# A change to a kernel

A Trainium2 kernel in raw Bass. Each change is traced through the code before it is run; then its result is given, and at the end why.

## The inputs

From the reference program:

~~~python
kernel_name = 'mk_adj_ffn_d2_adj_r2_b4b8c9'
~~~

The reference program's inputs, by name, type and shape:

~~~text
x: float32 [4096, 256]
adj: float32 [4096, 4096]
L0_gnn_W: float32 [256, 256]
L0_gnn_b: float32 [256]
L0_ffn_Wg: float32 [256, 8]
L0_ffn_bg: float32 [8]
L0_ffn_W1: float32 [8, 256, 1024]
L0_ffn_b1: float32 [8, 1024]
L0_ffn_W2: float32 [8, 1024, 256]
L0_ffn_b2: float32 [8, 256]
L1_gnn_W: float32 [256, 256]
L1_gnn_b: float32 [256]
~~~

## The kernel

This version passes the check below. Parts that the changes do not touch are left out, as marked.

~~~python
import concourse.bass as bass
from concourse import mybir
P = 128
T = 4096
NT = T // P
D = 256
DC = D // P
F = 1024
FC = F // P
E = 8
G = 8
NG = NT // G
SWEEP = 1024
NS = T // SWEEP
OT = SWEEP // P
JU = 4
NJG = NT // JU
SLOT = 256
# ... lines 19 to 21 left out
BLOCKS = 2 * MAX_PAIRS * SR
WS = 64.0
YS = 256.0
EPS = 1e-5
F32 = mybir.dt.float32
F16 = mybir.dt.float16
I32 = mybir.dt.int32
U8 = mybir.dt.uint8
# ... lines 30 to 32 left out
ds = bass.ds
UNITS = 2 * E * DC
W2_UNIT0 = E * DC
STAGES = 4
class Steps:
    def __init__(self, eng, sem, base=0):
        self.eng, self.sem, self.base, self.n = eng, sem, base, 0
    def did(self, ins):
        ins.then_inc(self.sem, 1)
        self.n += 1
    def wait(self):
        self.eng.wait_ge(self.sem, self.base + self.n)
    def link(self, ins):
        self.did(ins)
        self.wait()
def program(nc, x, adjT, W0, b0, Wg, bg, W1, b1t, W2, b2, WL, bL, identity, upper, out):
    adj8 = nc.dram_tensor("adj8", [NS, P, NT, SWEEP], U8, kind="Internal").ap()
    ln_rows = nc.dram_tensor("ln_rows", [T + P, 2 * D], F16, kind="Internal").ap()
    x_rows = nc.dram_tensor("x_rows", [T + P, D], F32, kind="Internal").ap()
    end = nc.sbuf_usable_end - 32
    bottom = -(-nc.sbuf_base // 64) * 64
    X_AT = (end - NT * D * 4) // 64 * 64
    W_AT = X_AT + NT * D * 4 - UNITS * 2 * 1024 * 2
    size = {F32: 4, F16: 2, I32: 4, U8: 1}
    class Region:
        def __init__(self, at, top):
            self.at, self.top = at, top
        def __call__(self, name, shape, dt):
            n = size[dt]
            for k in shape[1:]:
                n *= k
            t = nc.alloc_sbuf_tensor_at(name, shape, dt, offset=self.at)
            self.at += -(-n // 64) * 64
            assert self.at <= self.top, (name, self.at, self.top)
            return t
    keep = Region(bottom, W_AT)
    ident = keep("ident", [P, P], F32)
    ident16 = keep("ident16", [P, P], F16)
    before = keep("before", [P, P], F32)
    ones = keep("ones", [P, P], F32)
    zeros16 = keep("zeros16", [P, P], F16)
    b0_all = keep("b0_all", [P, D], F32)
    bL_all = keep("bL_all", [P, D], F32)
    bg_all = keep("bg_all", [P, E], F32)
    w0s = keep("w0s", [P, 2, DC, D], F16)
# ... lines 78 to 84 stand in the diff
    ve = keep("ve", [P, G], F32)
    std = keep("std", [P, G], F32)
    rstd = keep("rstd", [P, G], F32)
    nt1 = keep("nt1", [P, G], F32)
    nt2 = keep("nt2", [P, G], F32)
    degp = keep("degp", [P, NS, NT], F32)
    rdeg = keep("rdeg", [P, NT], F32)
    dinv = keep("dinv", [P, NT], F32)
    tokens = keep("tokens", [P, BLOCKS + 2 * SR], I32)
    gates = keep("gates", [P, BLOCKS], F32)
    table = keep("table", [P, 64], I32)
    xn = keep("xn", [P, 2, D], F32)
    WORK_AT = keep.at
# ... lines 98 to 106 stand in the diff
        if name not in sems:
            sems[name] = nc.alloc_semaphore(name)
        return sems[name]
    def norm_stats(v, st, tile, tag, turn):
        st.did(v.memset(carry[:, 0:1], 0.0))
        for b in range(G):
            st.did(v.bn_stats(stats[:, b, :], tile(b)))
        st.wait()
# ... lines 115 to 117 left out
        st.wait()
        v.tensor_scalar(ve[:, :], mv[:, :, 1], EPS, None, ALU.add).then_inc(sem(tag + "var_ready"), 1)
# ... lines 120 to 126 left out
    NORM_STEPS = 2 * G + 8
    V_NORM3 = NORM_STEPS + G + 28
    def norm_root(a, tag, turn):
        a.wait_ge(sem(tag + "var_ready"), turn + 1)
        a.activation(std[:, :], ve[:, :], ACT.Sqrt).then_inc(sem(tag + "std_ready"), 1)
    def transpose_tile(pe, src, dst):
        for c in range(DC):
            last = pe.transpose(dst[:, c * P:(c + 1) * P], src[:, c * P:(c + 1) * P], ident[:, :])
        return last
    def product(pe, dst, hi, lo, w):
        k = 0
        for c in range(DC):
            for left, right in ((hi, 0), (lo, 0), (hi, 1)):
# ... lines 140 to 157 stand in the diff
              (wg_sb[:, :, :], Wg.rearrange("(c p) n -> p c n", p=P)),
# ... lines 159 to 192 stand in the diff
            v.sem_inc(sem("adj_h_ready"), JU)
# ... lines 194 to 293 stand in the diff
            pe.sem_inc(sem("xT_ps_ready"), 2)
            pe.sem_inc(sem("hid_ps_ready"), 2)
# ... lines 296 to 337 stand in the diff
    second = w("second", [P, NT, E], F32)
    both = w("both", [P, NT, E], F32)
    rev = w("rev", [P, E], F32)
# ... lines 341 to 348 left out
    cnt = w("cnt", [P, NT], F32)
# ... lines 350 to 358 left out
    spare_i = w("spare_i", [P, 1], I32)
    spare = w("spare", [P, 1], F32)
# ... lines 361 to 367 stand in the diff
        return ap.unsqueeze(1).broadcast_to([P, NT, E])
    def over_experts(ap):
        return ap.unsqueeze(2).broadcast_to([P, NT, E])
# ... lines 371 to 380 stand in the diff
                            dst = dst.rearrange("p (f d) -> p f d", d=D)
                            src = src.rearrange("a p f d -> p (a f) d")
                        else:
                            src = src.rearrange("a p f -> p (a f)")
                        sp.dma_start(dst, src).then_inc(sem(f"unit_loaded{b}"), 16)
            for g in range(NG):
                mine_v = lambda rows: rows[g * G * P:(g + 1) * G * P, :].rearrange("(n p) d -> p n d", p=P)
                sp.wait_ge(sem("gn_ready"), 2 + (g + 1) * G)
# ... lines 389 to 419 stand in the diff
            st.link(v.tensor_tensor(col[3][:, :], dinv[:, :], dinv[:, :], ALU.mult))
            st.link(v.tensor_tensor(col[2][:, :], col[3][:, :], col[1][:, :], ALU.mult))
            st.link(v.tensor_scalar(col[3][:, :], col[2][:, :], -0.5, 1.5, ALU.mult, ALU.add))
# ... lines 423 to 425 left out
            per = NORM_STEPS
            with v.Fori(0, NG) as g:
                n = g * G
                st = Steps(v, sem("v_norm1"), g * per)
                v.wait_ge(sem("x1_ready"), n + G)
# ... lines 431 to 438 left out
                                        mv[:, k, 0:1], rstd[:, k:k + 1], ALU.subtract, ALU.mult).then_inc(sem("gn_ready"), 1)
# ... lines 440 to 504 left out
            with v.Fori(0, NT // 2) as h:
                for i in range(4):
# ... lines 507 to 510 left out
                    for k, factor in enumerate((number, wt[i % 2])):
                        last = v.tensor_scalar(blk_hot[i][:, k, :], count[:, 0:BLOCKS], blk[:, i % 2, ds(n, 1)],
                                               factor[:, ds(n, 1)], ALU.is_equal, ALU.mult)
                    last.then_inc(sem("blk_hot_ready"), 1)
# ... lines 515 to 523 left out
            st.did(v.tensor_copy(gates[:, :], pb[5][:, BLOCKS:2 * BLOCKS]))
            st.link(v.tensor_scalar(lack[:, :], pb[5][:, 0:BLOCKS], 0.0, spare[:, 0:1], ALU.is_equal, ALU.mult))
            st.link(v.tensor_tensor(lack[:, :], pb[5][:, 0:BLOCKS], lack[:, :], ALU.add))
# ... lines 527 to 539 stand in the diff
            a.sem_inc(sem("gT_ready"), 2)
            a.wait_ge(sem("cnt_ready"), 1)
            a.activation(col[2][:, :], col[1][:, :], ACT.Sqrt).then_inc(sem("cnt_root"), 1)
# ... lines 543 to 549 stand in the diff
                if g + 1 < NG:
                    means(g + 1)
                norm_root(a, "n1_", g)
                for k in range(G + 1):
                    if k < G:
                        a.wait_ge(sem("gn_ready"), n + k + 1 + 2)
                        a.copy(rows16[:, n + k, 0:D], xn[:, k % 2, :]).then_inc(sem("rows_hi_ready"), 1)
                    if k >= 1:
# ... lines 558 to 560 left out
                        a.copy(gT[:, q % 2, :], pb[q % 2][:, 0:D]).then_inc(sem("gT_ready"), 1)
# ... lines 562 to 575 stand in the diff
            pe.sem_inc(sem("gates_used"), 2)
            with pe.Fori(0, NG) as g:
                n = g * G
                for k in range(G + 1):
                    if k < G:
                        pe.wait_ge(sem("gn_ready"), n + k + 1 + 2)
                        pe.wait_ge(sem("gT_ready"), n + k + 1)
                        transpose_tile(pe, xn[:, k % 2, :], pb[k % 2]).then_inc(sem("gT_ps_ready"), 1)
                    if k >= 1:
                        q = k - 1
                        pe.wait_ge(sem("gT_ready"), n + q + 1 + 2)
                        for c in range(DC):
                            last = pe.matmul(pb[2][:, ds((n + q) * E, E)], gT[:, q % 2, c * P:(c + 1) * P], wg_sb[:, c, :],
# ... lines 589 to 599 left out
            with pe.Fori(0, NT // 2) as h:
                for i in range(4):
# ... lines 602 to 604 left out
                    pe.matmul(pb[5][:, 0:2 * BLOCKS], row_hot[i][:, :], blk_hot[i][:, :, :].rearrange("p k a -> p (k a)"),
                              start=False, stop=False, skip_group_check=True).then_inc(sem("inverse_used"), 1)
# ... lines 607 to 610 left out
    act_h = [w(f"act_h{i}", [P, 2, FC, SLOT], F16) for i in range(2)]
    y = [w(f"y{i}", [P, SR, D], F32) for i in range(2)]
    FQ = FC // 2
# ... lines 614 to 621 stand in the diff
            pool.sem_inc(sem("token_ready"), 1)
            pairs = pool.value_load(table[0:1, PAIRS_AT:PAIRS_AT + 1], min_val=1, max_val=MAX_PAIRS)
            def gather(s, i):
                pool.tensor_copy(token[i][:, :], tokens[:, ds(s * SR, SR)]).then_inc(sem("token_ready"), 1)
                pool.wait_ge(sem("token_ready"), s + 2)
                pool.sem_inc(sem("waited"), 1)
# ... lines 628 to 642 left out
                    pool.sem_inc(sem("waited"), 1)
# ... lines 644 to 647 left out
                        pool.sem_inc(sem("waited"), 1)
# ... lines 649 to 653 left out
        def _(pe):
# ... lines 655 to 657 left out
            def transposes(i):
                dst = pb[i][:, :].bitcast(F16).rearrange("p (h c n) -> p h c n", h=2, c=DC)
                for h in range(2):
                    for c in range(DC):
                        for r in range(SR):
                            last = pe.transpose(dst[:, h, c, r * P:(r + 1) * P],
                                                rows[i][:, r, h * D + c * P:h * D + (c + 1) * P], ident16[:, :])
                last.then_inc(sem("rT_ps_ready"), 1)
            pe.wait_ge(sem("rows_loaded0"), 16 * SR)
            transposes(0)
            with pe.Fori(0, pairs) as pr:
                for i in range(2):
# ... lines 670 to 672 left out
                    for q in range(FQ):
                        pe.wait_ge(sem("act_f_ready"), s * FQ + q + 1)
                        for k in range(2):
                            f = 2 * q + k
                            m = 0
# ... lines 678 to 684 stand in the diff
                    pe.wait_ge(sem(f"rows_loaded{1 - i}"), (pr + i) * (16 * SR) + 16 * SR)
# ... lines 686 to 688 left out
                    for q in range(FQ):
                        pe.wait_ge(sem("act_h_ready"), s * FQ + q + 1 + FQ)
                        for k in range(2):
                            f = 2 * q + k
                            for ah, wh in ((0, 0), (0, 1), (1, 0)):
                                for r in range(SR):
                                    last = pe.matmul(pb[6 + r][:, 0:D], act_h[i][:, ah, f, r * P:(r + 1) * P],
# ... lines 696 to 700 left out
        def _(a):
            a.sem_inc(sem("act_f_ready"), FQ)
            pairs = a.value_load(table[0:1, PAIRS_AT:PAIRS_AT + 1], min_val=1, max_val=MAX_PAIRS)
            with a.Fori(0, pairs) as pr:
                for i in range(2):
                    s = pr * 2 + i
                    e = a.value_load(table[0:1, ds(s, 1)], min_val=0, max_val=E - 1)
                    for q in range(FQ):
                        a.wait_ge(sem("act_ps_ready"), s * FQ + q + 1)
                        a.wait_ge(sem("act_h_ready"), s * FQ + q + 1)
                        for k in range(2):
                            last = a.activation(act_f[q][:, k, :], pb[2 + q][:, k * SLOT:(k + 1) * SLOT], ACT.Gelu,
                                                bias=b1_sb[:, ds(e * FC + (2 * q + k), 1)], scale=1.0 / WS)
                        last.then_inc(sem("act_f_ready"), 1)
        @block.vector
        def _(v):
            v.sem_inc(sem("rT_ready"), 1)
            v.sem_inc(sem("act_h_ready"), FQ)
            v.sem_inc(sem("y_taken"), 2)
            v.sem_inc(sem("y_scaled"), SR)
            pairs = v.value_load(table[0:1, PAIRS_AT:PAIRS_AT + 1], min_val=1, max_val=MAX_PAIRS)
# ... lines 722 to 727 stand in the diff
                for i in range(2):
                    s = pr * 2 + i
                    e = v.value_load(table[0:1, ds(s, 1)], min_val=0, max_val=E - 1)
                    v.wait_ge(sem("y_ps_ready"), s + 1)
                    for q in range(FQ):
                        v.wait_ge(sem("act_f_ready"), s * FQ + q + 1 + FQ)
                        hi = act_h[i][:, 0, 2 * q:2 * q + 2, :]
                        v.tensor_copy(hi, act_f[q][:, :, :]).then_inc(sem("act_hi_ready"), 1)
                        v.wait_ge(sem("act_hi_ready"), s * FQ + q + 1)
# ... lines 737 to 742 left out
                    for r in range(SR):
                        last = v.scalar_tensor_tensor(out=y_f[:, r, :], in0=pb[6 + r][:, 0:D], scalar=1.0 / WS,
# ... lines 745 to 755 left out
    AFTER_FEAT = w.at
    scale = nc.alloc_sbuf_tensor_at("scale", [P, G], F32, offset=AFTER_FEAT)
# ... lines 758 to 761 left out
        def _(sp):
            for g in range(NG):
                sp.dma_start(x_sb[:, g * G:(g + 1) * G, :], x_rows[g * G * P:(g + 1) * G * P, :].rearrange("(n p) d -> p n d", p=P)
                             ).then_inc(sem("x2_loaded"), 16)
                sp.wait_ge(sem("x2_loaded"), g * 16 + 16)
# ... lines 767 to 791 left out
        def _(a):
            a.sem_inc(sem("own_ready"), 2)
            with a.Fori(0, NG) as g:
                n = g * G
                norm_root(a, "n2_", g)
                for k in range(G):
                    a.wait_ge(sem("scaled_ready"), n + k + 1)
                    a.mul(feat[:, ds(n + k, 1), 0, :].rearrange("p a d -> p (a d)"), shift_f[:, k % 2, :], YS
                          ).then_inc(sem("feat_hi_ready"), 1)
                    a.activation(own[:, ds(n + k, 1), :].rearrange("p a d -> p (a d)"), shift_f[:, k % 2, :], ACT.Copy,
                                 scale=dinv[:, ds(n + k, 1)]).then_inc(sem("own_ready"), 1)
# ... lines 803 to 834 left out
    mine = lambda s: pb[4 * (s % 2):4 * (s % 2) + 4]
    other = lambda s: pb[4 * ((s + 1) % 2):4 * ((s + 1) % 2) + 4]
    with nc.Block() as block:
        @block.sync
        def _(sp):
            with sp.Fori(0, NS) as s:
                with sp.Fori(0, NJG // 2) as jp:
                    for i in range(2):
                        sp.wait_ge(sem("flags_ready"), ((s * (NJG // 2) + jp) * 2 + i) * JU + JU)
                        sp.dma_start(packed[i][:, :, :], adj8[ds(s, 1), :, ds((jp * 2 + i) * JU, JU), :].rearrange("a p j i -> p (a j) i")
                                     ).then_inc(sem(f"packed_loaded{i}"), 16)
            sp.wait_ge(sem("out_ready"), NG)
            sp.dma_start(out_v[:, (NG - 1) * G:, :], z[:, :, :]).then_inc(sem("last_stored"), 16)
            sp.wait_ge(sem("last_stored"), 16)
# ... lines 849 to 1004 left out
            def tile_sums(s, turn, jg, b):
                pe.wait_ge(sem("flags_ready"), turn * JU + b + 1 + 2 * JU)
                for i in range(OT):
                    for h in range(2):
                        last = pe.matmul(mine(s)[i // 2][:, (i % 2) * D:(i % 2 + 1) * D], flags[b][:, i * P:(i + 1) * P],
                                         feat[:, ds(jg * JU + b, 1), h, :].rearrange("p a d -> p (a d)"),
                                         start=False, stop=False, skip_group_check=True)
                last.then_inc(sem("flags_used"), 1)
# ... lines 1013 to 1076 left out
~~~

## The check

Each version is built for the chip and then run in the instruction-level simulator with its race detector on. The run must end, and the outputs must be finite and agree with the reference within bounds. A version can fail by a data race, a semaphore race, a deadlock, NaN or inf, wrong values, a read of memory that it has not written, or a refusal by the build. The simulator fills memory that was never written with NaN and refuses most reads of bytes that still belong to an earlier tile.

## Change 1, to the kernel above

~~~diff
--- before.py
+++ after.py
@@ -78,7 +78,6 @@
     wLs = keep("wLs", [P, 2, DC, D], F16)
     wg_sb = keep("wg_sb", [P, DC, E], F32)
     b1_sb = keep("b1_sb", [P, E * FC], F32)
-    b2_all = keep("b2_all", [P, E, D], F32)
     stats = keep("stats", [P, G, 6], F32)
     mv = keep("mv", [P, G, 2], F32)
     carry = keep("carry", [P, 2], F32)
@@ -98,9 +97,13 @@
     x_sb = Region(X_AT, end)("x_sb", [P, NT, D], F32)
     experts = Region(W_AT, end)("experts", [P, UNITS, 2, 1024], F16)
     work = Region(WORK_AT, W_AT)
-    agg = work("agg", [P, NT, D + 1], F32)
+    agg = work("agg", [P, NT, D], F32)
     rows16 = agg[:, :, :].bitcast(F16)
     AFTER_AGG = work.at
+    HALF_UNIT = 512
+    w1_flat = experts[:, 0:W2_UNIT0, :, :].rearrange("p u h (k f) -> p (u h k) f", f=HALF_UNIT)
+    def w1_part(half, h):
+        return w1_flat[:, ds(half * 2 + h, 1), :].rearrange("p a f -> p (a f)")
     pb = [nc.alloc_psum_tensor(f"bank{i}", [P, 512], F32) for i in range(8)]
     sems = {}
     def sem(name):
@@ -140,18 +143,25 @@
                 last = pe.matmul(dst[:, 0:D], left[:, c, :], w[:, right, c, :], start=(k == 0), stop=(k == 3 * DC - 1))
                 k += 1
         return last
-    w = Region(W_AT, X_AT)
-    hid_hi = w("hid_hi", [P, NT, D + 1], F16)
+    w = Region(W_AT + W2_UNIT0 * 4096, end)
+    hid_hi = w("hid_hi", [P, NT, D], F16)
     hid_lo = w("hid_lo", [P, NT, D], F16)
     adj_f = [w(f"adj_f{b}", [P, SWEEP], F32) for b in range(JU)]
     adj_h = [w(f"adj_h{b}", [P, SWEEP], F16) for b in range(JU)]
-    adj_b = [w(f"adj_b{b}", [P, SWEEP], U8) for b in range(JU)]
     w = Region(AFTER_AGG, W_AT)
+    adj_b = w("adj_b", [P, JU, SWEEP], U8)
+    seen = w("seen", [P, NS, SWEEP], F16)
     xT_hi = w("xT_hi", [P, 2, DC, P], F16)
     xT_lo = w("xT_lo", [P, 2, DC, P], F16)
     hid_f = w("hid_f", [P, 2, D], F32)
-    w_f = w("w_f", [P, 2, DC, D], F32)
     zrow = w("zrow", [P, 2 * D], F16)
+    ones16 = w("ones16", [P, 1], F16)
+    stats0 = w("stats0", [P, NT, 6], F32)
+    mv0 = w("mv0", [P, NT, 2], F32)
+    norm0 = [w(f"norm0{i}", [P, NT], F32) for i in range(5)]
+    half_f = w("half_f", [P, 2, DC, D], F32)
+    w_f = half_f
+    assert 2 * W2_UNIT0 == NS * NJG
     consts = [(ident[:, :], identity), (before[:, :], upper),
               (w_f[:, 0, :, :], W0.rearrange("(c p) n -> p c n", p=P)),
               (w_f[:, 1, :, :], WL.rearrange("(c p) n -> p c n", p=P)),
@@ -159,34 +169,57 @@
               (b0_all[:, :], b0.rearrange("(a n) -> a n", a=1).partition_broadcast(P)),
               (bL_all[:, :], bL.rearrange("(a n) -> a n", a=1).partition_broadcast(P)),
               (bg_all[:, :], bg.rearrange("(a n) -> a n", a=1).partition_broadcast(P)),
-              (b1_sb[:, :], b1t),
-              (b2_all[:, :, :].rearrange("p e n -> p (e n)"), b2.rearrange("(a e) n -> a (e n)", a=1).partition_broadcast(P))]
+              (b1_sb[:, :], b1t)]
     x_v = x.rearrange("(n p) d -> p n d", p=P)
     adj_v = adjT.rearrange("(j p) i -> j p i", p=P)
-    PROJ = G + 3
+    W1_half = W1.rearrange("e (c p) (h f) -> h (e c) p f", p=P, f=HALF_UNIT)
+    half_v = half_f[:, :, :, :].rearrange("p a c n -> p (a c n)")[:, 0:HALF_UNIT]
+    mine = lambda s: pb[4 * (s % 2):4 * (s % 2) + 4]
+    other = lambda s: pb[4 * ((s + 1) % 2):4 * ((s + 1) % 2) + 4]
+    COUNT_BANK = 0
+    assert NS % 2 == 0 and COUNT_BANK < 4
+    STEPS0 = JU + 3
     with nc.Block() as block:
         @block.sync
         def _(sp):
             for dst, src in consts:
                 sp.dma_start(dst, src).then_inc(sem("consts_loaded"), 16)
-            for g in range(NG):
-                sp.dma_start(x_sb[:, g * G:(g + 1) * G, :], x_v[:, g * G:(g + 1) * G, :]).then_inc(sem("x_loaded"), 16)
-                sp.wait_ge(sem("x_loaded"), g * 16 + 16)
-            with sp.Fori(0, NS) as s:
-                with sp.Fori(0, NJG) as jg:
-                    for b in range(JU):
-                        sp.wait_ge(sem("adj_h_ready"), s * NT + jg * JU + b + 1)
-                        sp.dma_start(adj_f[b][:, :], adj_v[ds(jg * JU + b, 1), :, ds(s * SWEEP, SWEEP)].rearrange("a p i -> p (a i)")
-                                     ).then_inc(sem(f"adj_f_full{b}"), 16)
+            with sp.Fori(0, 2) as h:
+                with sp.Fori(0, NS // 2) as k:
+                    with sp.Fori(0, NJG) as jg:
+                        for b in range(JU):
+                            sp.wait_ge(sem("adj_h_ready"), h * (NS // 2 * NT) + k * NT + jg * JU + b + 1)
+                            sp.dma_start(adj_f[b][:, :], adj_v[ds(jg * JU + b, 1), :, ds(h * (NS // 2 * SWEEP) + k * SWEEP, SWEEP)]
+                                         .rearrange("a p i -> p (a i)")).then_inc(sem(f"adj_f_full{b}"), 16)
+                        sp.wait_ge(sem("w1_lo"), h * (NS // 2 * NJG) + k * NJG + jg + 1)
+                        sp.dma_start(half_v, W1_half[ds(h, 1), ds(k * NJG + jg, 1)].rearrange("a b p f -> p (a b f)")
+                                     ).then_inc(sem("w1_loaded"), 16)
         @block.gpsimd
         def _(pool):
             pool.memset(zrow[:, :].bitcast(F32), 0.0).then_inc(sem("zrow_set"), 1)
             pool.memset(ones[:, :], 1.0).then_inc(sem("ones_set"), 1)
-            pool.memset(hid_hi[:, :, D:D + 1], 1.0).then_inc(sem("ones_set"), 1)
+            pool.memset(ones16[:, :], 1.0).then_inc(sem("ones_set"), 1)
             pool.memset(zeros16[:, :], 0.0).then_inc(sem("ones_set"), 1)
+            pool.memset(seen[:, :, :].bitcast(F32), 0.0).then_inc(sem("seen_set"), 1)
             pool.wait_ge(sem("zrow_set"), 1)
             pool.dma_start(ln_rows[T:, :], zrow[:, 0:2 * D]).then_inc(sem("spare_zeroed"), 16)
             pool.dma_start(x_rows[T:, :], zrow[:, :].bitcast(F32)).then_inc(sem("spare_zeroed"), 16)
+            pool.wait_ge(sem("seen_set"), 1)
+            pool.sem_inc(sem("seen_ready"), JU)
+            pool.wait_ge(sem("w_lo_ready"), 2)
+            pool.sem_inc(sem("w1_lo"), 1)
+            for s in range(NS):
+                total = seen[:, s, :]
+                with pool.Fori(0, NJG) as jg:
+                    for b in range(JU):
+                        q = jg * JU + (s * NT + b)
+                        pool.wait_ge(sem("adj_h_ready"), q + 1 + JU)
+                        pool.wait_ge(sem("seen_ready"), q + JU)
+                        pool.tensor_tensor(total, total, adj_h[b][:, :], ALU.add).then_inc(sem("seen_ready"), 1)
+                    u = jg + s * NJG
+                    pool.wait_ge(sem("w1_hi"), u + 1)
+                    pool.sem_inc(sem("waited"), 1)
+                    pool.tensor_tensor(w1_part(u, 1), half_v, w1_part(u, 0), ALU.subtract).then_inc(sem("w1_lo"), 1)
             pool.wait_ge(sem("spare_zeroed"), 32)
         @block.vector
         def _(v):
@@ -194,100 +227,138 @@
             v.sem_inc(sem("xT_lo_ready"), 2)
             v.sem_inc(sem("hid_f_ready"), 2)
             v.sem_inc(sem("hid_lo_ready"), 2)
-            st = Steps(v, sem("v_const"))
+            def flags_tile(s, turn, b):
+                q = turn * JU + b
+                v.wait_ge(sem(f"adj_f_full{b}"), turn * 16 + 16)
+                v.wait_ge(sem("adj_h_used"), q + 1)
+                v.wait_ge(sem("adj_b_ready"), q + 1)
+                v.wait_ge(sem("seen_ready"), q + 1)
+                v.tensor_scalar(adj_h[b][:, :], adj_f[b][:, :], 0.0, None, ALU.not_equal).then_inc(sem("adj_h_ready"), 1)
+            def hidden_step(n, k):
+                if k < JU:
+                    v.wait_ge(sem("xT_ps_ready"), n + k + 1)
+                    v.tensor_scalar(xn[:, k % 2, :], agg[:, ds(n + k, 1), :].rearrange("p a d -> p (a d)"),
+                                    mv0[:, ds(n + k, 1), 0:1].rearrange("p a d -> p (a d)"), norm0[1][:, ds(n + k, 1)],
+                                    ALU.subtract, ALU.mult).then_inc(sem("xn_ready"), 1)
+                if 0 <= k - 1 < JU:
+                    q = k - 1
+                    v.wait_ge(sem("xT_hi_ready"), n + q + 1)
+                    v.wait_ge(sem("hid_ps_ready"), n + q + 1)
+                    v.tensor_tensor(xT_lo[:, q % 2, :, :].rearrange("p c n -> p (c n)"), pb[4 + q % 2][:, 0:D],
+                                    xT_hi[:, q % 2, :, :].rearrange("p c n -> p (c n)"), ALU.subtract
+                                    ).then_inc(sem("xT_lo_ready"), 1)
+                if 0 <= k - 2 < JU:
+                    q = k - 2
+                    v.wait_ge(sem("hid_ps_ready"), n + q + 1 + 2)
+                    v.wait_ge(sem("hid_lo_ready"), n + q + 1)
+                    v.wait_ge(sem("hid_hi_ready"), n + q + 1)
+                    v.scalar_tensor_tensor(out=hid_f[:, q % 2, :], in0=pb[6 + q % 2][:, 0:D], scalar=1.0 / WS,
+                                           in1=b0_all[:, :], op0=ALU.mult, op1=ALU.add).then_inc(sem("hid_f_ready"), 1)
+                if 0 <= k - 3 < JU:
+                    q = k - 3
+                    v.wait_ge(sem("hid_hi_ready"), n + q + 1 + 2)
+                    v.tensor_tensor(hid_lo[:, ds(n + q, 1), :].rearrange("p a d -> p (a d)"), hid_f[:, q % 2, :],
+                                    hid_hi[:, ds(n + q, 1), :].rearrange("p a d -> p (a d)"), ALU.subtract
+                                    ).then_inc(sem("hid_lo_ready"), 1)
+            st = Steps(v, sem("v_norm0"))
+            var, r, t1, t2, root = norm0
+            for n in range(NT):
+                if n % G == 0:
+                    v.wait_ge(sem(f"x_loaded{n // G}"), 16)
+                    st.did(v.memset(carry[:, 0:1], 0.0))
+                st.did(v.bn_stats(stats0[:, n, :], agg[:, n, :]))
+                if n % G == G - 1:
+                    st.wait()
+            for n in range(NT):
+                st.did(v.bn_aggr(mv0[:, n, :], stats0[:, n, :]))
+            st.wait()
+            v.tensor_scalar(var[:, :], mv0[:, :, 1], EPS, None, ALU.add).then_inc(sem("n0_var_ready"), 1)
+            v.wait_ge(sem("n0_std_ready"), 1)
+            st.link(v.reciprocal(r[:, :], root[:, :]))
+            st.link(v.tensor_tensor(t1[:, :], r[:, :], r[:, :], ALU.mult))
+            st.link(v.tensor_tensor(t2[:, :], t1[:, :], var[:, :], ALU.mult))
+            st.link(v.tensor_scalar(t1[:, :], t2[:, :], -0.5, 1.5, ALU.mult, ALU.add))
+            st.link(v.tensor_tensor(t2[:, :], t1[:, :], r[:, :], ALU.mult))
+            st.link(v.tensor_copy(r[:, :], t2[:, :]))
             v.wait_ge(sem("consts_loaded"), 16 * len(consts))
             v.tensor_copy(ident16[:, :], ident[:, :]).then_inc(sem("ident16_ready"), 1)
-            v.wait_ge(sem("w_hi_ready"), 2)
             for k, ws in enumerate((w0s, wLs)):
-                last = v.scalar_tensor_tensor(out=ws[:, 1, :, :], in0=w_f[:, k, :, :], scalar=WS, in1=ws[:, 0, :, :],
-                                              op0=ALU.mult, op1=ALU.subtract)
-                last.then_inc(sem("w_lo_ready"), 1)
-            per = NORM_STEPS
-            with v.Fori(0, NG) as g:
-                st = Steps(v, sem("v_norm0"), g * per)
-                v.wait_ge(sem("x_loaded"), g * 16 + 16)
-                norm_stats(v, st, lambda b: x_sb[:, ds(g * G + b, 1), :].rearrange("p a d -> p (a d)"), "n0_", g)
-                assert st.n == per
-                for k in range(PROJ):
-                    n, b = g * G, k % 2
-                    if k < G:
-                        v.wait_ge(sem("xT_ps_ready"), n + k + 1)
-                        v.tensor_scalar(xn[:, b, :], x_sb[:, ds(n + k, 1), :].rearrange("p a d -> p (a d)"),
-                                        mv[:, k, 0:1], rstd[:, k:k + 1], ALU.subtract, ALU.mult).then_inc(sem("xn_ready"), 1)
-                    if 0 <= k - 1 < G:
-                        q = k - 1
-                        v.wait_ge(sem("xT_hi_ready"), n + q + 1)
-                        v.wait_ge(sem("hid_ps_ready"), n + q + 1)
-                        v.tensor_tensor(xT_lo[:, q % 2, :, :].rearrange("p c n -> p (c n)"), pb[q % 2][:, 0:D],
-                                        xT_hi[:, q % 2, :, :].rearrange("p c n -> p (c n)"), ALU.subtract
-                                        ).then_inc(sem("xT_lo_ready"), 1)
-                    if 0 <= k - 2 < G:
-                        q = k - 2
-                        v.wait_ge(sem("hid_ps_ready"), n + q + 1 + 2)
-                        v.wait_ge(sem("hid_lo_ready"), n + q + 1)
-                        v.wait_ge(sem("hid_hi_ready"), n + q + 1)
-                        v.scalar_tensor_tensor(out=hid_f[:, q % 2, :], in0=pb[2 + q % 2][:, 0:D], scalar=1.0 / WS,
-                                               in1=b0_all[:, :], op0=ALU.mult, op1=ALU.add).then_inc(sem("hid_f_ready"), 1)
-                    if 0 <= k - 3 < G:
-                        q = k - 3
-                        v.wait_ge(sem("hid_hi_ready"), n + q + 1 + 2)
-                        v.tensor_tensor(hid_lo[:, ds(n + q, 1), :].rearrange("p a d -> p (a d)"), hid_f[:, q % 2, :],
-                                        hid_hi[:, ds(n + q, 1), 0:D].rearrange("p a d -> p (a d)"), ALU.subtract
-                                        ).then_inc(sem("hid_lo_ready"), 1)
-            with v.Fori(0, NS) as s:
+                v.wait_ge(sem("w_hi_ready"), k + 1)
+                v.scalar_tensor_tensor(out=ws[:, 1, :, :], in0=w_f[:, k, :, :], scalar=WS, in1=ws[:, 0, :, :],
+                                       op0=ALU.mult, op1=ALU.subtract).then_inc(sem("w_lo_ready"), 1)
+            for k in range(STEPS0):
+                hidden_step(0, k)
+            with v.Fori(0, NJG - 1) as jg:
+                for k in range(STEPS0):
+                    if k < JU:
+                        flags_tile(0, jg, k)
+                    hidden_step((jg + 1) * JU, k)
+            for b in range(JU):
+                flags_tile(0, NJG - 1, b)
+            for s in range(1, NS):
                 with v.Fori(0, NJG) as jg:
                     for b in range(JU):
-                        q = s * NT + jg * JU + b
-                        v.wait_ge(sem(f"adj_f_full{b}"), (s * NJG + jg) * 16 + 16)
-                        v.wait_ge(sem("adj_h_used"), q + 1)
-                        v.wait_ge(sem("adj_b_ready"), q + 1)
-                        v.tensor_scalar(adj_h[b][:, :], adj_f[b][:, :], 0.0, None, ALU.not_equal
-                                        ).then_inc(sem("adj_h_ready"), 1)
+                        flags_tile(s, jg + s * NJG, b)
         @block.scalar
         def _(a):
             a.sem_inc(sem("adj_b_ready"), JU)
-            for b in range(JU):
-                a.sem_inc(sem(f"adj_b_stored{b}"), 16)
+            a.sem_inc(sem("adj_b_stored"), 16)
             a.sem_inc(sem("hid_hi_ready"), 2)
+            for g in range(NG):
+                a.dma_start(agg[:, g * G:(g + 1) * G, :], x_v[:, g * G:(g + 1) * G, :]).then_inc(sem(f"x_loaded{g}"), 16)
             a.wait_ge(sem("consts_loaded"), 16 * len(consts))
             for k, ws in enumerate((w0s, wLs)):
                 a.mul(ws[:, 0, :, :], w_f[:, k, :, :], WS).then_inc(sem("w_hi_ready"), 1)
-            with a.Fori(0, NG) as g:
-                norm_root(a, "n0_", g)
-                for k in range(PROJ):
-                    n = g * G
-                    if 0 <= k - 1 < G:
-                        q = k - 1
-                        a.wait_ge(sem("xT_ps_ready"), n + q + 1 + 2)
-                        a.wait_ge(sem("hid_ps_ready"), n + q + 1)
-                        a.copy(xT_hi[:, q % 2, :, :].rearrange("p c n -> p (c n)"), pb[q % 2][:, 0:D]
-                               ).then_inc(sem("xT_hi_ready"), 1)
-                    if 0 <= k - 2 < G:
-                        q = k - 2
-                        a.wait_ge(sem("hid_f_ready"), n + q + 1 + 2)
-                        a.copy(hid_hi[:, ds(n + q, 1), 0:D].rearrange("p a d -> p (a d)"), hid_f[:, q % 2, :]
-                               ).then_inc(sem("hid_hi_ready"), 1)
-            with a.Fori(0, NS) as s:
-                with a.Fori(0, NJG) as jg:
-                    for b in range(JU):
-                        q = s * NT + jg * JU + b
-                        a.wait_ge(sem("adj_h_ready"), q + 1 + JU)
-                        a.wait_ge(sem(f"adj_b_stored{b}"), (s * NJG + jg) * 16 + 16)
-                        a.activation(adj_b[b][:, :], adj_h[b][:, :], ACT.Copy,
-                                     accum_out=degp[:, ds(s, 1), ds(jg * JU + b, 1)].rearrange("p a j -> p (a j)")
-                                     ).then_inc(sem("adj_b_ready"), 1)
-                        a.wait_ge(sem("adj_b_ready"), q + 1 + JU)
-                        a.dma_start(adj8[ds(s, 1), :, ds(jg * JU + b, 1), :].rearrange("a p j i -> p (a j i)"),
-                                    adj_b[b][:, :]).then_inc(sem(f"adj_b_stored{b}"), 16)
-                for i in range(OT):
-                    if i < OT - 1:
-                        a.wait_ge(sem("sums_ready"), (s * NJG + NJG - 1) * (OT - 1) + i + 1)
-                    else:
-                        a.wait_ge(sem("adj_h_used"), s * NT + NT + JU)
-                    a.copy(agg[:, ds(s * OT + i, 1), :].rearrange("p a d -> p (a d)"), pb[i][:, 0:D + 1]
-                           ).then_inc(sem("sums_taken"), 1)
+            a.wait_ge(sem("n0_var_ready"), 1)
+            a.activation(norm0[4][:, :], norm0[0][:, :], ACT.Sqrt).then_inc(sem("n0_std_ready"), 1)
+            def pack(s, turn, jg, b):
+                q = turn * JU + b
+                a.wait_ge(sem("adj_h_ready"), q + 1 + JU)
+                if b == 0:
+                    a.wait_ge(sem("adj_b_stored"), turn * 16 + 16)
+                a.activation(adj_b[:, b, :], adj_h[b][:, :], ACT.Copy,
+                             accum_out=degp[:, s, ds(jg * JU + b, 1)]).then_inc(sem("adj_b_ready"), 1)
+            def end_turn(s, turn, jg):
+                a.wait_ge(sem("adj_b_ready"), turn * JU + JU + JU)
+                a.dma_start(adj8[s, :, ds(jg * JU, JU), :], adj_b[:, :, :]).then_inc(sem("adj_b_stored"), 16)
+                a.wait_ge(sem("w1_loaded"), turn * 16 + 16)
+                a.mul(half_v, half_v, WS).then_inc(sem("w1_scaled"), 1)
+                a.wait_ge(sem("w1_scaled"), turn + 1)
+                a.copy(w1_part(turn, 0), half_v).then_inc(sem("w1_hi"), 1)
+            def hidden_step(n, k):
+                if 0 <= k - 1 < JU:
+                    q = k - 1
+                    a.wait_ge(sem("xT_ps_ready"), n + q + 1 + 2)
+                    a.wait_ge(sem("hid_ps_ready"), n + q + 1)
+                    a.copy(xT_hi[:, q % 2, :, :].rearrange("p c n -> p (c n)"), pb[4 + q % 2][:, 0:D]
+                           ).then_inc(sem("xT_hi_ready"), 1)
+                if 0 <= k - 2 < JU:
+                    q = k - 2
+                    a.wait_ge(sem("hid_f_ready"), n + q + 1 + 2)
+                    a.copy(hid_hi[:, ds(n + q, 1), :].rearrange("p a d -> p (a d)"), hid_f[:, q % 2, :]
+                           ).then_inc(sem("hid_hi_ready"), 1)
+            for k in range(STEPS0):
+                hidden_step(0, k)
+            with a.Fori(0, NJG - 1) as jg:
+                for k in range(STEPS0):
+                    if k < JU:
+                        pack(0, jg, jg, k)
+                    hidden_step((jg + 1) * JU, k)
+                end_turn(0, jg, jg)
             for b in range(JU):
-                a.wait_ge(sem(f"adj_b_stored{b}"), 16 * NS * NJG + 16)
+                pack(0, NJG - 1, NJG - 1, b)
+            end_turn(0, NJG - 1, NJG - 1)
+            for s in range(NS):
+                if s:
+                    with a.Fori(0, NJG) as jg:
+                        for b in range(JU):
+                            pack(s, jg + s * NJG, jg, b)
+                        end_turn(s, jg + s * NJG, jg)
+                a.wait_ge(sem("adj_h_used"), (s + 1) * NT + JU)
+                for i in range(OT // 2):
+                    n = s * OT + 2 * i
+                    a.copy(agg[:, n:n + 2, :].rearrange("p a d -> p (a d)"), mine(s)[i][:, :]).then_inc(sem("sums_taken"), 1)
+            a.wait_ge(sem("adj_b_stored"), 16 * NS * NJG + 16)
         @block.tensor
         def _(pe):
             pe.sem_inc(sem("adj_h_used"), JU)
@@ -296,42 +367,59 @@
             pe.wait_ge(sem("consts_loaded"), 16 * len(consts))
             pe.wait_ge(sem("ones_set"), 3)
             pe.wait_ge(sem("w_lo_ready"), 2)
-            with pe.Fori(0, NG) as g:
-                for k in range(G + 1):
-                    n = g * G
-                    if k < G:
-                        pe.wait_ge(sem("xn_ready"), n + k + 1)
-                        pe.wait_ge(sem("xT_lo_ready"), n + k + 1)
-                        transpose_tile(pe, xn[:, k % 2, :], pb[k % 2]).then_inc(sem("xT_ps_ready"), 1)
-                    if k >= 1:
-                        q = k - 1
-                        pe.wait_ge(sem("xT_lo_ready"), n + q + 1 + 2)
-                        pe.wait_ge(sem("hid_f_ready"), n + q + 1)
-                        product(pe, pb[2 + q % 2], xT_hi[:, q % 2, :, :], xT_lo[:, q % 2, :, :], w0s
-                                ).then_inc(sem("hid_ps_ready"), 1)
+            def hidden_transpose(n, k):
+                pe.wait_ge(sem("xn_ready"), n + k + 1)
+                pe.wait_ge(sem("xT_lo_ready"), n + k + 1)
+                transpose_tile(pe, xn[:, k % 2, :], pb[4 + k % 2]).then_inc(sem("xT_ps_ready"), 1)
+            def hidden_product(n, q):
+                pe.wait_ge(sem("xT_lo_ready"), n + q + 1 + 2)
+                pe.wait_ge(sem("hid_f_ready"), n + q + 1)
+                product(pe, pb[6 + q % 2], xT_hi[:, q % 2, :, :], xT_lo[:, q % 2, :, :], w0s
+                        ).then_inc(sem("hid_ps_ready"), 1)
+            def tile_sums(s, turn, jg, b):
+                pe.wait_ge(sem("adj_h_ready"), turn * JU + b + 1 + JU)
+                for i in range(OT):
+                    for part in (hid_hi, hid_lo):
+                        last = pe.matmul(mine(s)[i // 2][:, (i % 2) * D:(i % 2 + 1) * D], adj_h[b][:, i * P:(i + 1) * P],
+                                         part[:, ds(jg * JU + b, 1), :].rearrange("p a d -> p (a d)"),
+                                         start=False, stop=False, skip_group_check=True)
+                last.then_inc(sem("adj_h_used"), 1)
+            def open_sums(s):
+                for bank in mine(s):
+                    pe.matmul(bank[:, :], zeros16[:, :], w0s[:, :, 0, :], start=True, stop=False, skip_group_check=True)
+            for k in range(JU + 1):
+                if k < JU:
+                    hidden_transpose(0, k)
+                if k:
+                    hidden_product(0, k - 1)
+            open_sums(0)
+            with pe.Fori(0, NJG - 1) as jg:
+                n = (jg + 1) * JU
+                pe.wait_ge(sem("hid_lo_ready"), jg * JU + JU + 2)
+                for b in range(JU):
+                    tile_sums(0, jg, jg, b)
+                    hidden_transpose(n, b)
+                    if b:
+                        hidden_product(n, b - 1)
+                hidden_product(n, JU - 1)
             pe.wait_ge(sem("hid_lo_ready"), NT + 2)
-            pe.sem_inc(sem("sums_taken"), OT)
-            with pe.Fori(0, NS) as s:
-                for i in range(OT):
-                    pe.wait_ge(sem("sums_taken"), s * OT + i + 1)
-                    pe.matmul(pb[i][:, 0:D + 1], zeros16[:, :], hid_hi[:, 0, :], start=True, stop=False, skip_group_check=True)
+            for b in range(JU):
+                tile_sums(0, NJG - 1, NJG - 1, b)
+            for s in range(1, NS):
+                if s >= 2:
+                    pe.wait_ge(sem("sums_taken"), (s - 1) * (OT // 2))
+                open_sums(s)
                 with pe.Fori(0, NJG) as jg:
                     for b in range(JU):
-                        q = s * NT + jg * JU + b
-                        pe.wait_ge(sem("adj_h_ready"), q + 1 + JU)
-                        for i in range(OT):
-                            block_T = adj_h[b][:, i * P:(i + 1) * P]
-                            pe.matmul(pb[i][:, 0:D + 1], block_T, hid_hi[:, ds(jg * JU + b, 1), :].rearrange("p a d -> p (a d)"),
-                                      start=False, stop=False, skip_group_check=True)
-                            last = pe.matmul(pb[i][:, 0:D], block_T, hid_lo[:, ds(jg * JU + b, 1), :].rearrange("p a d -> p (a d)"),
-                                             start=False, stop=(b == JU - 1), skip_group_check=True)
-                            if b == JU - 1 and i < OT - 1:
-                                last.then_inc(sem("sums_ready"), 1)
-                        last.then_inc(sem("adj_h_used"), 1)
+                        tile_sums(s, jg + s * NJG, jg, b)
+            pe.wait_ge(sem("sums_taken"), (NS - 1) * (OT // 2))
+            pe.wait_ge(sem("seen_ready"), NS * NT + JU)
+            for n in range(NT):
+                pe.matmul(pb[COUNT_BANK][:, n:n + 1], seen[:, n // OT, (n % OT) * P:(n % OT + 1) * P], ones16[:, :],
+                          start=True, stop=True)
     w = Region(AFTER_AGG, W_AT)
     stage = [w(f"stage{b}", [P, 1024], F32) for b in range(STAGES)]
     gT = w("gT", [P, 2, D], F32)
-    w = Region(W_AT + W2_UNIT0 * 4096, X_AT)
     score = w("score", [P, NT, E], F32)
     key = w("key", [P, NT, E], F32)
     first = w("first", [P, NT, E], F32)
@@ -361,7 +449,6 @@
     row_hot = [w(f"row_hot{i}", [P, P], F32) for i in range(4)]
     blk_hot = [w(f"blk_hot{i}", [P, 2, BLOCKS], F32) for i in range(4)]
     lack = w("lack", [P, BLOCKS], F32)
-    W1_u = W1.rearrange("e (c p) f -> (e c) p f", p=P)
     W2_u = W2.rearrange("e (h f p) d -> (e h) p f d", p=P, f=FC // 2)
     PAIRS_AT = 2 * MAX_PAIRS
     def over_tiles(ap):
@@ -371,10 +458,12 @@
     with nc.Block() as block:
         @block.sync
         def _(sp):
-            def load_units(part, view, n):
+            for g in range(NG):
+                sp.dma_start(x_sb[:, g * G:(g + 1) * G, :], x_v[:, g * G:(g + 1) * G, :]).then_inc(sem(f"x_again{g}"), 16)
+            def load_units(view, n):
                 with sp.Fori(0, n // STAGES) as turn:
                     for b in range(STAGES):
-                        sp.wait_ge(sem("unit_lo"), part + turn * STAGES + b + 1)
+                        sp.wait_ge(sem("unit_lo"), turn * STAGES + b + 1)
                         dst = stage[b][:, :]
                         src = view[ds(turn * STAGES + b, 1)]
                         if len(src.shape) == 4:
@@ -389,31 +478,37 @@
                 sp.dma_start(mine_v(x_rows), x_sb[:, g * G:(g + 1) * G, :]).then_inc(sem("x1_stored"), 16)
                 sp.wait_ge(sem("rows_lo_ready"), 2 + (g + 1) * G)
                 sp.dma_start(mine_v(ln_rows), rows16[:, g * G:(g + 1) * G, 0:2 * D]).then_inc(sem("ln_stored"), 16)
-            load_units(0, W1_u, W2_UNIT0)
-            load_units(W2_UNIT0, W2_u, UNITS - W2_UNIT0)
+            load_units(W2_u, UNITS - W2_UNIT0)
             sp.wait_ge(sem("x1_stored"), 16 * NG)
             sp.wait_ge(sem("ln_stored"), 16 * NG)
         @block.gpsimd
         def _(pool):
+            pool.sem_inc(sem("unit_lo"), STAGES)
             pool.iota(slots_i[:, :], [[1, 2 * MAX_PAIRS]], base=0, channel_multiplier=0).then_inc(sem("slots_ready"), 1)
             pool.iota(number_i[:, :], [[P, NT]], base=1, channel_multiplier=1).then_inc(sem("slots_ready"), 1)
             pool.iota(count_i[:, :], [[1, P]], base=0, channel_multiplier=0).then_inc(sem("slots_ready"), 1)
             pool.iota(spare_i[:, :], [[1, 1]], base=T + 1, channel_multiplier=1).then_inc(sem("slots_ready"), 1)
-            with pool.Fori(0, NG) as g:
-                for b in range(G):
-                    tile = x_sb[:, ds(g * G + b, 1), :].rearrange("p a d -> p (a d)")
-                    pool.wait_ge(sem("mean_ready"), g * G + b + 1)
-                    pool.tensor_tensor(tile, tile, agg[:, ds(g * G + b, 1), 0:D].rearrange("p a d -> p (a d)"), ALU.add
-                                       ).then_inc(sem("x1_ready"), 1)
+            for g in range(NG):
+                pool.wait_ge(sem(f"x_again{g}"), 16)
+                for n in range(g * G, (g + 1) * G):
+                    pool.wait_ge(sem("mean_ready"), n + 1)
+                    pool.tensor_tensor(x_sb[:, n, :], x_sb[:, n, :], agg[:, n, :], ALU.add).then_inc(sem("x1_ready"), 1)
+            with pool.Fori(0, (UNITS - W2_UNIT0) // STAGES) as turn:
+                for b in range(STAGES):
+                    u = turn * STAGES + b
+                    pool.wait_ge(sem("unit_hi"), u + 1)
+                    pool.sem_inc(sem("waited"), 1)
+                    pool.tensor_tensor(experts[:, ds(u + W2_UNIT0, 1), 1, :].rearrange("p a f -> p (a f)"), stage[b][:, :],
+                                       experts[:, ds(u + W2_UNIT0, 1), 0, :].rearrange("p a f -> p (a f)"), ALU.subtract
+                                       ).then_inc(sem("unit_lo"), 1)
         @block.vector
         def _(v):
             v.sem_inc(sem("gn_ready"), 2)
             v.sem_inc(sem("rows_lo_ready"), 2)
-            v.sem_inc(sem("unit_lo"), STAGES)
             st = Steps(v, sem("v_deg"))
             st.link(v.tensor_reduce(col[0][:, :], degp[:, :, :].rearrange("p s j -> p j s"), AX, ALU.add))
             v.reciprocal(rdeg[:, :], col[0][:, :]).then_inc(sem("rdeg_ready"), 1)
-            st.link(v.tensor_scalar(cnt[:, :], agg[:, :, D], 1.0, None, ALU.add))
+            st.link(v.tensor_scalar(cnt[:, :], pb[COUNT_BANK][:, 0:NT], 1.0, None, ALU.add))
             v.tensor_scalar(col[1][:, :], cnt[:, :], 1e-30, None, ALU.max).then_inc(sem("cnt_ready"), 1)
             v.wait_ge(sem("cnt_root"), 1)
             st.link(v.reciprocal(dinv[:, :], col[2][:, :]))
@@ -527,13 +622,6 @@
             st.did(v.tensor_scalar(tokens[:, 0:BLOCKS], lack[:, :], -1.0, None, ALU.add))
             st.link(v.tensor_scalar(tokens[:, BLOCKS:BLOCKS + 2 * SR], spare[:, 0:1].broadcast_to([P, 2 * SR]), -1.0, None, ALU.add))
             v.sem_inc(sem("routing_done"), 1)
-            with v.Fori(0, UNITS // STAGES) as turn:
-                for b in range(STAGES):
-                    u = turn * STAGES
-                    v.wait_ge(sem("unit_hi"), u + b + 1)
-                    v.scalar_tensor_tensor(out=experts[:, ds(u + b, 1), 1, :].rearrange("p a f -> p (a f)"), in0=stage[b][:, :],
-                                           scalar=WS, in1=experts[:, ds(u + b, 1), 0, :].rearrange("p a f -> p (a f)"),
-                                           op0=ALU.mult, op1=ALU.subtract).then_inc(sem("unit_lo"), 1)
         @block.scalar
         def _(a):
             a.sem_inc(sem("rows_hi_ready"), 2)
@@ -543,7 +631,7 @@
             a.wait_ge(sem("rdeg_ready"), 1)
             def means(g):
                 for n in range(g * G, (g + 1) * G):
-                    a.activation(agg[:, n, 0:D], agg[:, n, 0:D], ACT.Copy, scale=rdeg[:, n:n + 1]).then_inc(sem("mean_ready"), 1)
+                    a.activation(agg[:, n, :], agg[:, n, :], ACT.Copy, scale=rdeg[:, n:n + 1]).then_inc(sem("mean_ready"), 1)
             means(0)
             for g in range(NG):
                 n = g * G
@@ -562,14 +650,16 @@
             a.wait_ge(sem("logits_ready"), 1)
             a.activation(score[:, :, :].rearrange("p n e -> p (n e)"), key[:, :, :].rearrange("p n e -> p (n e)"),
                          ACT.Exp).then_inc(sem("exp_ready"), 1)
-            a.wait_ge(sem("routing_done"), 1)
             a.wait_ge(sem("x1_stored"), 16 * NG)
-            for part, n in ((0, W2_UNIT0), (W2_UNIT0, UNITS - W2_UNIT0)):
-                with a.Fori(0, n // STAGES) as turn:
-                    for b in range(STAGES):
-                        a.wait_ge(sem(f"unit_loaded{b}"), (part // STAGES) * 16 + turn * 16 + 16)
-                        a.mul(experts[:, ds(turn * STAGES + part + b, 1), 0, :].rearrange("p a f -> p (a f)"), stage[b][:, :], WS
-                              ).then_inc(sem("unit_hi"), 1)
+            a.wait_ge(sem("gn_ready"), NT + 2)
+            with a.Fori(0, (UNITS - W2_UNIT0) // STAGES) as turn:
+                for b in range(STAGES):
+                    u = turn * STAGES + b
+                    a.wait_ge(sem(f"unit_loaded{b}"), turn * 16 + 16)
+                    a.mul(stage[b][:, :], stage[b][:, :], WS).then_inc(sem("unit_scaled"), 1)
+                    a.wait_ge(sem("unit_scaled"), u + 1)
+                    a.copy(experts[:, ds(u + W2_UNIT0, 1), 0, :].rearrange("p a f -> p (a f)"), stage[b][:, :]
+                           ).then_inc(sem("unit_hi"), 1)
         @block.tensor
         def _(pe):
             pe.sem_inc(sem("gT_ps_ready"), 2)
@@ -614,8 +704,13 @@
     token = [w(f"token{i}", [P, SR], I32) for i in range(2)]
     token_y = w("token_y", [P, SR], I32)
     y_f = w("y_f", [P, SR, D], F32)
+    b2_all = w("b2_all", [P, E, D], F32)
     UH = 1024 // D
     with nc.Block() as block:
+        @block.sync
+        def _(sp):
+            sp.dma_start(b2_all[:, :, :].rearrange("p e n -> p (e n)"), b2.rearrange("(a e) n -> a (e n)", a=1).partition_broadcast(P)
+                         ).then_inc(sem("b2_loaded"), 16)
         @block.gpsimd
         def _(pool):
             pool.sem_inc(sem("y_free"), 2)
@@ -678,7 +773,7 @@
                             for c in range(DC):
                                 for wh, xh in ((0, 0), (0, 1), (1, 0)):
                                     last = pe.matmul(pb[2 + q][:, k * SLOT:(k + 1) * SLOT],
-                                                     experts[:, ds(e * DC + c, 1), wh, f * P:(f + 1) * P].rearrange("p a m -> p (a m)"),
+                                                     w1_part(e * DC + (f // FQ * W2_UNIT0 + c), wh)[:, (f % FQ) * P:(f % FQ + 1) * P],
                                                      rT[i][:, xh, c, :], start=(m == 0), stop=(m == 5))
                                     m += 1
                         last.then_inc(sem("act_ps_ready"), 1)
@@ -722,6 +817,7 @@
             def take_rows(i):
                 v.tensor_copy(rT[i][:, :, :, :].rearrange("p h c n -> p (h c n)"), pb[i][:, :].bitcast(F16)
                               ).then_inc(sem("rT_ready"), 1)
+            v.wait_ge(sem("b2_loaded"), 16)
             v.wait_ge(sem("rT_ps_ready"), 1 + 1)
             take_rows(0)
             with v.Fori(0, pairs) as pr:
~~~

### Trace

1. Hunks in order.
- `b2_all` leaves `keep`.
- `agg` narrows to D; `w1_part` cuts units 0–15 into 64 chunks of 512.
- `hid_*`, `adj_f`, `adj_h` move to `W_AT+65536`; new `adj_b`, `seen`, `ones16`, `stats0`, `mv0`, `norm0`; `w_f` aliases `half_f`.
- SP loads W1 halves into `half_v` (`w1_lo`, `w1_loaded`); Pool sums `seen` and writes W1 lo parts.
- DVE normalises from `agg`; hidden steps interleave with sweep 0, banks 4–7.
- ACT loads x into `agg`, packs, writes W1 hi parts, copies sums.
- PE alternates `mine(s)`; counts go to bank 0.
- Routing tiles follow `gT`; `W1_u` goes.
- Block 2: `x_again{g}`, W2 units only, lo part on Pool, `cnt` from PSUM, `routing_done` wait removed.
- Block 3: `b2_all` load, new W1 index, `b2_loaded` wait.

2. Space. `X_AT = W_AT+98304`. The upper region holds 16384+16384+16384+8192 = 57344 of at least 65536 bytes. `adj_f` and `adj_h` lie on `x_sb`, which no printed block-1 line touches any more. Below `W_AT` about 81920 bytes remain; `keep` takes 12224 plus `tokens` and `gates`, `agg` 32768, leaving roughly 36000. Block 1 needs 4096+8192+2048+2048+1024+64+768+256+640+4096 = 23232. Block 2 needs 18432 for `stage` and `gT`, plus 7488 and `blk_hot`, `lack` for printed routing tiles. Lines 341–348 and 350–358 are left out, so that total cannot be formed. In block 3 the 8192 bytes of `b2_all` equal what `keep` gave up.

3. x in `agg`. DVE waits `x_loaded{g}` ≥ 16, one semaphore per DMA, before `bn_stats`. Each group ends in `st.wait()`, `bn_aggr` follows, and the Newton chain is linked step by step; `var` is covered by the round trip `n0_var_ready`, `n0_std_ready`. Can the sums overwrite x too early? ACT waits `adj_h_used` ≥ 36 for s=0. That count comes from `tile_sums(0, 7, 7, 3)`, issued after PE waited `xn_ready` ≥ 32. All reads of x precede the first copy.

4. `half_v` is the first 512 floats of `w_f`, the W0 copy. SP turn 0 waits `w1_lo` ≥ 1, which Pool raises after `w_lo_ready` ≥ 2; DVE waited `w_hi_ready` before each of those. Turn t: DMA, `w1_loaded` ≥ 16t+16, `a.mul`, `w1_scaled` ≥ t+1, copy, `w1_hi` ≥ t+1, Pool subtract, `w1_lo` = t+2, which SP turn t+1 awaits. One DMA is in flight at a time. Turn 31 waits 32, 512, 32, 32, all reached.

5. W1 index. SP turn `h*16+k*8+jg` loads half h of unit `k*8+jg`; ACT and Pool use `jg+s*8` with s = 2h+k, the same number. The read is `e*2 + (f//4)*16 + c`, columns `(f%4)*128`. For e=3, c=1, f=5: chunk pair 23, loaded at h=1, unit 7 = 3·2+1, columns 512+128 = f·128. The largest chunk is 31·2+1 = 63. The adjacency column `h*2048+k*1024` equals s·1024.

6. `seen`. Pool zeroes it, waits `seen_set`, primes `seen_ready` to 4. Add q waits `adj_h_ready` ≥ q+5 (tile q written) and `seen_ready` ≥ q+4 (add q−1 complete), so consecutive Pool adds are chained. DVE rewrites `adj_h[b]` at q=4 after `seen_ready` ≥ 5, `adj_h_used` ≥ 5, `adj_b_ready` ≥ 5. The final value 132 equals `NS*NT+JU`. Operands are all SBUF; sums reach at most 32, exact in F16.

7. `adj_b`. `pack` with b=0 waits `adj_b_stored` ≥ 16t+16 (primed 16); the store waits `adj_b_ready` ≥ 4t+8. The closing wait 528 = 16+32·16 matches.

8. Can sweep 0 hang? With n = 4(jg+1): `xT_lo(n)` needs `xT_hi(n)`, behind `pack` 1 (flags 1, earlier on DVE) and transpose n (after sums 0). `hid_f(n)` needs product n, behind sums 1, transpose n+1 and `xT_lo(n)`, all from earlier DVE steps. `xT_lo(n+2)` needs `pack` 3, and flags 3 opens that same step. Flags of turn t need SP past `w1_lo` ≥ t, that is Pool turn t−2, and the adds of turn t−1. PE waits `hid_lo_ready` ≥ 4jg+6, the tiles of group jg, made one turn before. Every dependency points backwards.

9. PSUM. Sweep 0 accumulates in banks 0–3, transposes use 4–5, products 6–7. DVE reads bank 4+q%2 after `xT_hi_ready` ≥ n+q+1 (not primed), so it never meets ACT's read; PE rewrites the bank after `xT_lo_ready`. `open_sums(1)` writes 4–7 after `hid_lo_ready` ≥ 34, downstream of the last `hid_f`, and PE itself waited `xT_lo_ready` ≥ 34. The rhs `w0s[:, :, 0, :]` has 512 columns, one bank, so all bits are set over zeros. s=2 waits `sums_taken` ≥ 4, s=3 ≥ 8. Bank i holds tiles 2i and 2i+1, as the copy to `agg[:, n:n+2, :]` assumes.

10. Counts. PE waits `sums_taken` ≥ 12 (s=2, banks 0–3, emptied) and `seen_ready` ≥ 132; ACT meanwhile reads banks 4–7. The Trainium skill, "PSUM — Partial Sum Buffer", states that a first matmul clears bits and leaves data, so columns 0–31 survive. Each is Σ over partitions of `seen`, the old ones-column sum. These matmuls carry no increment; the read of `cnt` comes in the next block and rests on the block boundary, whose drain the Trainium skill does not describe. In block 2 the read is linked before any `gn_ready` increment past the primed 2, and the transpose into `pb[0]` waits `gn_ready` ≥ 3.

11. Block 2. Pool waits `x_again{g}` and `mean_ready` before each add. Units 24–31 lie on `x_sb`: ACT writes hi parts only after `x1_stored` ≥ 64 and `gn_ready` ≥ 34, and Pool's lo parts follow `unit_hi`. The removed `routing_done` wait guarded routing tiles under units 16–23; they now sit after `gT`, below `W_AT`. `stage[b]` is reloaded at `unit_lo` ≥ u+1, primed 4 by Pool, so after unit u−4's subtract, itself after ACT's copy. `rows16` is now 512 wide, exactly `0:2*D`.

12. Block 3. DVE waits `b2_loaded` ≥ 16 before its loop; the line naming `b2_all` as operand is left out but belongs to that DVE loop.

13. Weighing. No printed line gives an unordered access, a cycle or a wrong index. Open points: the block-2 space total (a build refusal if exceeded) and the unsignalled count matmuls. The riskiest new access is the W1 DMA over `w_f`, closed by `pool.wait_ge(sem("w_lo_ready"), 2)` ahead of the `w1_lo` priming. The version is expected to pass.

Verdict before the run: it passes the check (chance of passing: 66 in 100).

### Result

The version passed the check.

## Why change 1 passed

A near version failed with a semaphore race:

~~~text
SemaphoreRace: DVE (I-471) waits for semaphore $110 seen_ready >= 1, which can be met by Pool (I-227) (incremented it to 1) and also by Pool (I-231) (incremented it to 4): on hardware the wait may pass after either.
~~~

From that version to this one:

~~~diff
--- before.py
+++ after.py
@@ -201,21 +201,23 @@
             pool.memset(ones16[:, :], 1.0).then_inc(sem("ones_set"), 1)
             pool.memset(zeros16[:, :], 0.0).then_inc(sem("ones_set"), 1)
-            pool.memset(seen[:, :, :].bitcast(F32), 0.0).then_inc(sem("seen_ready"), 1)
+            pool.memset(seen[:, :, :].bitcast(F32), 0.0).then_inc(sem("seen_set"), 1)
             pool.wait_ge(sem("zrow_set"), 1)
             pool.dma_start(ln_rows[T:, :], zrow[:, 0:2 * D]).then_inc(sem("spare_zeroed"), 16)
             pool.dma_start(x_rows[T:, :], zrow[:, :].bitcast(F32)).then_inc(sem("spare_zeroed"), 16)
-            pool.sem_inc(sem("seen_ready"), JU - 1)
+            pool.wait_ge(sem("seen_set"), 1)
+            pool.sem_inc(sem("seen_ready"), JU)
             pool.wait_ge(sem("w_lo_ready"), 2)
             pool.sem_inc(sem("w1_lo"), 1)
-            with pool.Fori(0, NS) as s:
+            for s in range(NS):
+                total = seen[:, s, :]
                 with pool.Fori(0, NJG) as jg:
                     for b in range(JU):
-                        q = s * NT + jg * JU + b
-                        total = seen[:, ds(s, 1), :].rearrange("p a i -> p (a i)")
+                        q = jg * JU + (s * NT + b)
                         pool.wait_ge(sem("adj_h_ready"), q + 1 + JU)
                         pool.wait_ge(sem("seen_ready"), q + JU)
                         pool.tensor_tensor(total, total, adj_h[b][:, :], ALU.add).then_inc(sem("seen_ready"), 1)
-                    u = s * NJG + jg
+                    u = jg + s * NJG
                     pool.wait_ge(sem("w1_hi"), u + 1)
+                    pool.sem_inc(sem("waited"), 1)
                     pool.tensor_tensor(w1_part(u, 1), half_v, w1_part(u, 0), ALU.subtract).then_inc(sem("w1_lo"), 1)
             pool.wait_ge(sem("spare_zeroed"), 32)
@@ -496,4 +498,5 @@
                     u = turn * STAGES + b
                     pool.wait_ge(sem("unit_hi"), u + 1)
+                    pool.sem_inc(sem("waited"), 1)
                     pool.tensor_tensor(experts[:, ds(u + W2_UNIT0, 1), 1, :].rearrange("p a f -> p (a f)"), stage[b][:, :],
                                        experts[:, ds(u + W2_UNIT0, 1), 0, :].rearrange("p a f -> p (a f)"), ALU.subtract
~~~

The weakest place is the priming of `seen_ready`, a new semaphore. The first `flags_tile` on DVE waits `seen_ready` ≥ q+1 = 1.

In the near version two unordered increments fed it: the memset's `then_inc(sem("seen_ready"), 1)` and `pool.sem_inc(sem("seen_ready"), JU - 1)`, with a `zrow_set` wait and two DMA starts between them but no wait on that memset. The message names that wait (DVE I-471, ≥ 1) and two Pool instructions that raise the count to 1 and to 4; the counts fit the memset (+1) as I-227 and the `sem_inc` of 3 as I-231. The other lines that differ (the sweep loop unrolled, the order of sums in `q` and `u`, the `waited` increments) touch neither. The rule comes from the message: a wait that either of two increments, unordered with each other, can meet is a semaphore race. The Trainium skill, "PSUM — Partial Sum Buffer", agrees: a sequencer-only instruction waits only for earlier ones to be dispatched, so the 3 can land before the memset completes. DVE's early pass would be harmless, as it writes `adj_h` only, and Pool's first add waited for ≥ 4, both increments; harm on the chip is not run and unlikely.

This version gives the memset its own semaphore `seen_set`, waits with `pool.wait_ge(sem("seen_set"), 1)`, then raises `seen_ready` by `JU` = 4 in one step. The waits ≥ 1 to ≥ 4 have one source; each later value comes from one chained add, ending at 4+128 = 132.

The trace in hindsight. Step 6 decided it: "waits `seen_set`, primes `seen_ready` to 4" is the ordering the near version lacked, though step 13 ranked the W1 DMA over `w_f` as riskier. One figure in step 2 is false: the printed `keep` tiles without `tokens` and `gates` come to 12288 bytes, not 12224, which changes nothing that follows. Steps 2 (block-2 total) and 12 (the `b2_all` operand line) rested on left-out lines; step 10 rested on the block boundary for the count matmuls, which carry no increment. The pass settles that block 2 fits and that the simulator finds the `cnt` read ordered; on the chip that read is not run.

To carry over. When a change adds a semaphore that is primed with `sem_inc` and also raised by an engine instruction's `then_inc`, check the lowest waits on it: an increment that such a wait does not count but that could also meet it must be ordered after the wait or after the increments it counts; here the memset no longer raises `seen_ready` but its own `seen_set`.
